# A change to a kernel

A Trainium2 kernel in raw Bass. Each change is traced through the code before it is run; then its result is given, and at the end why.

## The inputs

From the reference program:

~~~python
kernel_name = 'mk_decoder_postln_d1_seqx_r8_f287f1'
~~~

The reference program's inputs, by name, type and shape:

~~~text
x: float32 [32, 64, 128]
ctx_1024: float32 [32, 64, 128]
L0_attn_wq_sem: float32 [128, 64]
L0_attn_wk_sem: float32 [128, 64]
L0_attn_wq_geo: float32 [128, 64]
L0_attn_wk_geo: float32 [128, 64]
L0_attn_wv: float32 [128, 128]
L0_attn_wo: float32 [128, 128]
L0_attn_k_sem_null: float32 [64]
L0_attn_k_geo_null: float32 [64]
L0_attn_v_null: float32 [128]
L0_xattn_Wq: float32 [128, 128]
L0_xattn_bq: float32 [128]
L0_xattn_Wk: float32 [128, 128]
L0_xattn_bk: float32 [128]
L0_xattn_Wv: float32 [128, 128]
L0_xattn_bv: float32 [128]
L0_xattn_Wo: float32 [128, 128]
L0_xattn_bo: float32 [128]
L0_ffn_W1: float32 [8, 128, 512]
L0_ffn_b1: float32 [8, 512]
L0_ffn_W2: float32 [8, 512, 128]
L0_ffn_b2: float32 [8, 128]
L0_ffn_Wr: float32 [128, 8]
L0_ffn_br: float32 [8]
~~~

## The kernel

This version passes the check below. Parts that the changes do not touch are left out, as marked.

~~~python
from contextlib import ExitStack
import numpy as np
import concourse.bass as bass
from concourse import mybir
ALU = mybir.AluOpType
ACT = mybir.ActivationFunctionType
AX = mybir.AxisListType
F32 = mybir.dt.float32
BF16 = mybir.dt.bfloat16
I32 = mybir.dt.int32
U32 = mybir.dt.uint32
P = 128
B, T, D = 32, 64, 128
H, HD = 16, 8
E, F = 8, 512
NT = B * T // P
BPT = P // T
EPS = 1e-5
STRIPS, HPS = 4, 4
FC = F // P
SLOTS = (NT * P + E * (P - 1)) // P
ROW = D + 2
NO_TOKEN = 1 << 20
SCALE = 0.5
RING = 6
GROUPS = NT // 4
PAIR = 2 * (HD + 1)
CONSTS = [("ident", 128), ("cos8", 8), ("sin4", 4), ("strip", 4), ("strip_head", 4), ("head16", 16),
          ("chan8", 8), ("batch_rows", 128), ("batch_tile", 128), ("tap_of", 64),
          ("band", 128), ("batch_ind", 2), ("rev8", 8), ("thresholds", 16), ("before8", 64),
          ("slot_j", SLOTS), ("minus_half", 16), ("causal", T), ("earlier", P)]
COL, _at = {}, 0
for _n, _w in CONSTS:
    COL[_n] = (_at, _at + _w)
    _at += _w
NCONST = _at
class Tile:
    def __init__(self, c, i=None, U=1):
        self.c, self.i, self.U = c, i, U
        self.n = c if i is None else i * U + c
    def __add__(self, k):
        return Tile(self.c + k, self.i, self.U)
    def ring(self, size):
        return self.c % size
    def turn(self, size):
        return self.c // size if self.i is None else self.i * (self.U // size) + self.c // size
def run_steps(eng, step, total, U, tail):
# ... lines 48 to 53 left out
def decoder_layer(nc, a, out):
    with ExitStack() as ctx:
        def sb(name, shape, dt=F32):
            return ctx.enter_context(nc.sbuf_tensor(name, shape, dt))
        def sem(name):
            return ctx.enter_context(nc.semaphore(name))
        rows_dram = nc.dram_tensor("token_rows", (SLOTS * P, ROW), F32, kind="Internal").ap()
        ps = ctx.enter_context(nc.psum_tensor("ps", [P, 8, 512], F32))
        consts = sb("consts", [P, NCONST])
        cb = sb("cb", [P, 128 + 512 + 128 + 128], BF16)
        wqk, wv, wo = sb("wqk", [P, 256]), sb("wv", [P, P]), sb("wo", [P, P])
        xattn_w = sb("xattn_w", [P, 4, P])
        cols = sb("cols", [P, 4])
        vnull_bc, bo_bc = sb("vnull_bc", [16, P]), sb("bo_bc", [P, P])
        wr, br_bc = sb("wr", [P, E]), sb("br_bc", [P, E])
        w1, w2 = sb("w1", [P, E * F]), sb("w2", [P, E * FC * D])
        b1_bc, b2_bc = sb("b1_bc", [P, E * F]), sb("b2_bc", [P, E * D])
        x_all, ctxT = sb("x_all", [P, NT, D]), sb("ctxT", [P, B * T])
        pad_row = sb("pad_row", [P, ROW])
        token_ids = sb("token_ids", [P, NT], I32)
        def const(name, parts=P):
            lo, hi = COL[name]
            return consts[0:parts, lo:hi]
        ident = const("ident")
        ident_b, mask_b, tri_b, ones_b = cb[:, 0:128], cb[:, 128:640], cb[:, 640:768], cb[:, 768:896]
        knull, vnull = sb("knull", [P, H]), sb("vnull", [H, H * (HD + 1)])
        bv_bc, wvo, bvo = sb("bv_bc", [P, P]), sb("wvo", [P, P]), sb("bvo", [P, P])
        xT = sb("xT", [P, 4, P])
        roped, rope_b = sb("roped", [P, 2, 256]), sb("rope_b", [P, 2, 128])
        qkT, q_strips, k4 = sb("qkT", [P, 2, 2 * P]), sb("q_strips", [P, 2, STRIPS, P]), sb("k4", [P, 2, BPT, HPS, T])
        v_blocks = sb("v_blocks", [P, 4, BPT * 8 * PAIR])
        null_s = sb("null_s", [P, 2, H])
        row_max, row_max2 = sb("row_max", [P, 2, H]), sb("row_max2", [P, 2, H])
        probs = sb("probs", [P, 2, H * T + H])
        probsT, nullT = sb("probsT", [P, 2, 8, P]), sb("nullT", [16, 2, P])
        rden, attn, attnT = sb("rden", [P, 2, H]), sb("attn", [P, 2, P]), sb("attnT", [P, 2, P])
# ... lines 90 to 109 left out
        z_token = sb("z_token", [P, RING, 1], I32)
        gxT, hid, gel, gelT = sb("gxT", [P, 2, P]), sb("hid", [P, 2, F]), sb("gel", [P, 2, F]), sb("gelT", [P, 2, F])
        z, z_stats, z_mv, z_rstd = sb("z", [P, 2, D]), sb("z_stats", [P, 2, 6]), sb("z_mv", [P, 2, 2]), sb("z_rstd", [P, 2, 2])
        z_out = sb("z_out", [P, RING, D])
        S = {name: sem(name) for name in """
            consts_in weights_in attn_in x_in0 x_in1 x_in2 x_in3 x_all_in ctxT_in ffn_in ids_in pad_row_in
            bf16_ready slots_empty blocks_clear blocks_zero knull_ready vnull_ready bv_ready wvo_ready bvo_done bvo_ready
            proj_done rope_b_done rope_done v_done qkT_ready null_taken q_ready k4_ready v_ready
            null_done null_sub exp0 exp1 scored0 scored1 used0 used1 max_a0 max_a1 max0 max1 probsT_done0 probsT_done1 probsT_ready
            attn_done attn_r attn_ready attnT_done attnT_ready wo_done wo_used y_ready y_stats y_all_ready
            agg_ready eps_ready rstd_ready x1_ready sums_ready sumT_ready sqk_done sk_ready sq_ready prod_ready
            mean_done m_max m_sub m_exp m_sum m_rec w_ready wt_ready wtok_done wtok_ready wtaps wperm_ready
            cw_done cw_ready circ_ready mix_done y2_ready y2_stats agg2_ready
# ... lines 123 to 128 left out
        x_in = [S[f"x_in{r}"] for r in range(4)]
        def count_first(eng, *values):
            values = [v if isinstance(v, int) else eng.to_reg(v) for v in values]
            eng.wait_ge(S["consts_in"], 16)
            return values if len(values) > 1 else values[0]
        class Experts:
            def __init__(self, eng):
                self.eng = eng
                self.regs = [eng.alloc_register(f"expert{r}") for r in range(RING)]
            def load(self, t):
                self.eng.reg_load(self.regs[t.ring(RING)], e_i[0:1, bass.ds(t.n, 1)])
            def of(self, t):
                return nc.snap(self.regs[t.ring(RING)], min_val=0, max_val=E - 1)
        scored, used, max_a, maxed, exped = ([S[f"{k}{half}"] for half in range(2)] for k in ("scored", "used", "max_a", "max", "exp"))
        probsT_done = [S["probsT_done0"], S["probsT_done1"]]
        gathered = [S[f"gathered{r}"] for r in range(RING)]
        stored = [S[f"out_st{r}"] for r in range(RING)]
        scores_ps = [ps[:, half, :].rearrange("p (h k) -> p h k", k=T) for half in range(2)]
        nullT_ps, wo_ps, null_ps = ps[0:16, 2, 0:P], ps[:, 2, 128:256], ps[:, 3, 0:H]
        probsT_ps = [ps[:, 4 + half, :] for half in range(2)]
        attn_ps, attnT_ps = ps[:, 6, 0:H * (HD + 1)], ps[:, 6, 256:384]
        proj_ps, qkT_ps, v_ps = ps[:, 7, 0:256], ps[:, 7, 0:256], ps[:, 7, 256:512]
        block = ctx.enter_context(nc.Block())
        @block.sync
        def _(sp):
            sp.dma_start(wqk[:, :], a["wqk"]).then_inc(S["attn_in"], 16)
            sp.dma_start(consts[:, :], a["consts"]).then_inc(S["consts_in"], 16)
            def load_x(t):
                if t.i is not None or t.c >= 4:
                    sp.wait_ge(S["v_done"], t.n - 3)
                sp.dma_start(xT[:, t.ring(4), :], a["xT"][:, bass.ds(t.n * P, P)]).then_inc(x_in[t.ring(4)], 16)
            for n in range(4):
                load_x(Tile(n))
            sp.dma_start(wv[:, :], a["wv"]).then_inc(S["attn_in"], 16)
            sp.dma_start(cols[:, :], a["cols"]).then_inc(S["attn_in"], 16)
            sp.dma_start(vnull_bc[:, :], a["v_null"].partition_broadcast(16)).then_inc(S["attn_in"], 16)
            sp.dma_start(wo[:, :], a["wo"]).then_inc(S["attn_in"], 16)
            sp.dma_start(x_all[:, :, :], a["x"].rearrange("(t p) d -> p t d", p=P)).then_inc(S["x_all_in"], 16)
            with sp.Fori(0, NT // 4 - 1) as i:
                for c in range(4, 8):
                    load_x(Tile(c, i, 4))
            def load_rows(t, static):
                r = t.ring(RING)
                if not static or t.c >= RING:
                    sp.wait_ge(S["token_taken"], t.n - (RING - 1))
                sp.dma_start(g_rows[:, r, :], rows_dram[bass.ds(t.n * P, P), :]).then_inc(gathered[r], 16)
            sp.wait_ge(S["scattered"], 16 * NT)
            for n in range(RING):
                load_rows(Tile(n), True)
            n0 = (SLOTS - RING) // RING
            with sp.Fori(0, n0) as i:
                for c in range(RING, 2 * RING):
                    load_rows(Tile(c, i, RING), False)
            for n in range(RING + RING * n0, SLOTS):
                load_rows(Tile(n), True)
        @block.gpsimd
        def _(pool):
# ... lines 186 to 193 left out
            pool.dma_start(rows_dram.rearrange("(j p) r -> p j r", p=P),
                           pad_row[:, :].unsqueeze(1).to_broadcast([P, SLOTS, ROW])).then_inc(S["slots_empty"], 16)
            pool.dma_start(w1[:, :], a["w1"]).then_inc(S["ffn_in"], 16)
            pool.dma_start(w2[:, :], a["w2"]).then_inc(S["ffn_in"], 16)
            pool.dma_start(b1_bc[:, :], a["b1"].partition_broadcast(P)).then_inc(S["ffn_in"], 16)
            pool.dma_start(b2_bc[:, :], a["b2"].partition_broadcast(P)).then_inc(S["ffn_in"], 16)
            pool.wait_ge(S["ids_in"], 16)
            nc.gpsimd.tensor_copy(rows[:, :, D + 1:D + 2].bitcast(I32).squeeze(2), token_ids[:, :])
            def rope_add(t):
                turn = count_first(pool, t.n + 1)
                pool.wait_ge(S["rope_b_done"], turn)
                r = t.ring(2)
                ra = roped[:, r, :].rearrange("p (h c) -> p h c", c=HD)[:, :, 0:4]
                nc.gpsimd.tensor_tensor(ra, ra, rope_b[:, r, :].rearrange("p (h c) -> p h c", c=4), ALU.add).then_inc(S["rope_done"], 1)
            def qk_blocks(t):
                turn = count_first(pool, t.n + 1)
                pool.wait_ge(S["qkT_ready"], turn)
                r = t.ring(2)
                nc.gpsimd.tensor_tensor(q_strips[:, r, :, :], qkT[:, r, 0:P].unsqueeze(1).to_broadcast([P, STRIPS, P]),
                                        const("strip").unsqueeze(2).to_broadcast([P, STRIPS, P]), ALU.mult)
                src = qkT[:, r, P:2 * P].rearrange("p (b k) -> p b k", b=BPT).unsqueeze(2).to_broadcast([P, BPT, HPS, T])
                m = const("strip_head").unsqueeze(1).unsqueeze(3).to_broadcast([P, BPT, HPS, T])
                nc.gpsimd.tensor_tensor(k4[:, r, :, :, :], src, m, ALU.mult).then_inc(S["k4_ready"], 1)
            for n in range(3):
                rope_add(Tile(n))
                qk_blocks(Tile(n))
            rope_add(Tile(3))
            def attn_step(t, static):
                qk_blocks(t + 3)
                if not static or t.c + 4 < NT:
                    rope_add(t + 4)
            run_steps(pool, attn_step, NT - 3, 4, 1)
            def inverse_std(k, mean_var, g, ready, eps_done, done):
                tiles = slice(4 * g, 4 * g + 4)
                pool.wait_ge(S[ready], 4 * g + 4)
                nc.gpsimd.tensor_scalar(var_eps[:, k, tiles], mean_var[:, tiles, 1], EPS, None, ALU.add).then_inc(S[eps_done], 1)
                pool.wait_ge(S[eps_done], g + 1)
                nc.gpsimd.tensor_tensor(rstd[:, k, tiles], var_eps[:, k, tiles], const("minus_half")[:, tiles], ALU.pow).then_inc(S[done], 1)
            for g in range(GROUPS):
                inverse_std(0, mv, g, "agg_ready", "eps_ready", "rstd_ready")
            for g in range(GROUPS):
                inverse_std(1, mv2, g, "agg2_ready", "eps2_ready", "rstd2_ready")
            pool.wait_ge(S["slots_ready"], 1)
            pool.wait_ge(S["gate_ready"], 1)
            pool.wait_ge(S["x2_ready"], NT)
            pool.wait_ge(S["slots_empty"], 16)
            for t in range(NT):
                pool.indirect_dma_start(out=rows_dram, out_offset=bass.IndirectOffsetOnAxis(ap=slots[:, t:t + 1], axis=0),
                                        in_=rows[:, t, :], in_offset=None, bounds_check=SLOTS * P - 1,
                                        oob_is_err=False).then_inc(S["scattered"], 16)
            def finish_tile(t, static):
                r, q = t.ring(2), t.ring(RING)
                pool.wait_ge(S["z_eps"], t.n + 1)
                nc.gpsimd.tensor_tensor(z_rstd[:, r, 1:2], z_rstd[:, r, 0:1], const("minus_half")[:, 0:1], ALU.pow).then_inc(S["z_rs"], 1)
                turn = count_first(pool, t.n + 1)
                pool.wait_ge(S["z_ready"], turn)
                pool.indirect_dma_start(out=out, out_offset=bass.IndirectOffsetOnAxis(ap=z_token[:, q, :].bitcast(U32), axis=0),
                                        in_=z_out[:, q, :], in_offset=None, bounds_check=NT * P - 1,
                                        oob_is_err=False).then_inc(stored[q], 16)
            for n in range(RING):
                finish_tile(Tile(n), True)
# ... lines 255 to 260 left out
            for r in range(RING):
                pool.wait_ge(stored[r], 16 * ((SLOTS - 1 - r) // RING + 1))
        @block.tensor
        def _(pe):
            def project(t):
                pe.wait_ge(x_in[t.ring(4)], (t.turn(4) + 1) * 16)
                if t.i is not None or t.c >= 1:
                    pe.wait_ge(S["v_ready"], t.n)
                nc.tensor.matmul(proj_ps, xT[:, t.ring(4), :], wqk[:, :], start=True, stop=True).then_inc(S["proj_done"], 1)
            def turn_qk(t):
                r = t.ring(2)
                pe.wait_ge(S["rope_done"], t.n + 1)
                nc.tensor.transpose(qkT_ps[:, 0:128], roped[:, r, 0:128], ident)
                nc.tensor.transpose(qkT_ps[:, 128:256], roped[:, r, 128:256], ident)
                for b in range(BPT):
                    for half in range(2):
                        last = nc.tensor.matmul(v_ps[64 * half:64 * half + 64, b * P:(b + 1) * P], xT[:, t.ring(4), b * T:(b + 1) * T],
                                                wv[:, :], start=True, stop=True)
                last.then_inc(S["v_done"], 1)
            def scores(t, half):
                r = t.ring(2)
                if half == 0:
                    pe.wait_ge(S["k4_ready"], t.n + 1)
                if t.i is not None or t.c >= 1:
                    pe.wait_ge(used[half], t.n)
                if half == 0:
                    nc.tensor.matmul(null_ps, qkT[:, r, 0:P], knull[:, :], start=True, stop=True).then_inc(S["null_done"], 1)
                nc.tensor.matmul(ps[:, half, :], ident_b, mask_b, start=True, stop=False, skip_group_check=True)
                for s in range(2):
                    for b in range(BPT):
                        last = nc.tensor.matmul(ps[b * T:(b + 1) * T, half, 256 * s:256 * s + 256],
                                                q_strips[:, r, 2 * half + s, b * T:(b + 1) * T],
                                                k4[:, r, b, :, :], start=False, stop=True, skip_group_check=True)
                last.then_inc(scored[half], 1)
            def turn_probs(t, half):
                r = t.ring(2)
                pe.wait_ge(exped[half], t.n + 1)
                for c in range(4 * half, 4 * half + 4):
                    last = nc.tensor.transpose(probsT_ps[half][:, (c % 4) * P:(c % 4 + 1) * P], probs[:, r, c * P:(c + 1) * P], ident)
                if half == 1:
                    if t.i is not None or t.c >= 2:
                        pe.wait_ge(S["wo_used"], t.n - 1)
                    last = nc.tensor.transpose(nullT_ps, probs[:, r, H * T:H * T + H], ident)
                last.then_inc(probsT_done[half], 1)
            def mix_values(t):
                r = t.ring(2)
                pe.wait_ge(S["probsT_ready"], t.n + 1)
                pe.wait_ge(S["v_ready"], t.n + 1)
                if t.i is not None or t.c >= 1:
                    pe.wait_ge(S["attnT_ready"], t.n)
                nc.tensor.matmul(attn_ps, nullT[:, r, :], vnull[:, :], start=True, stop=False, skip_group_check=True)
                for c in range(8):
                    for b in range(BPT):
                        at = PAIR * (8 * b + c)
                        last = nc.tensor.matmul(ps[b * T:(b + 1) * T, 6, PAIR * c:PAIR * (c + 1)], probsT[:, r, c, b * T:(b + 1) * T],
                                                v_blocks[:, t.ring(4), at:at + PAIR], start=False, stop=True, skip_group_check=True)
                last.then_inc(S["attn_done"], 1)
            def turn_attn(t):
                pe.wait_ge(S["attn_ready"], t.n + 1)
                nc.tensor.transpose(attnT_ps, attn[:, t.ring(2), :], ident).then_inc(S["attnT_done"], 1)
            def project_out(t):
                pe.wait_ge(S["attnT_ready"], t.n + 1)
                nc.tensor.matmul(wo_ps, attnT[:, t.ring(2), :], wo[:, :], start=True, stop=True).then_inc(S["wo_done"], 1)
            pe.wait_ge(S["attn_in"], 16 * 5)
            pe.wait_ge(S["consts_in"], 16)
            project(Tile(0))
            turn_qk(Tile(0))
            pe.wait_ge(S["bf16_ready"], 1)
            pe.wait_ge(S["knull_ready"], 1)
            pe.wait_ge(S["vnull_ready"], 1)
            project(Tile(1))
            turn_qk(Tile(1))
            scores(Tile(0), 0)
            scores(Tile(0), 1)
            project(Tile(2))
            turn_qk(Tile(2))
            project(Tile(3))
            def attn_step(t, static):
                for half in range(2):
                    if not static or t.c + 1 < NT:
                        scores(t + 1, half)
                    turn_probs(t, half)
                if not static or t.c >= 1:
                    turn_attn(t + -1)
                if not static or t.c + 3 < NT:
                    turn_qk(t + 3)
                mix_values(t)
                if not static or t.c >= 1:
                    project_out(t + -1)
                if not static or t.c + 4 < NT:
                    project(t + 4)
            for n in range(4):
                attn_step(Tile(n), True)
            with pe.Fori(0, (NT - 8) // 4) as i:
                for c in range(4, 8):
                    attn_step(Tile(c, i, 4), False)
            for n in range(NT - 4, NT):
                attn_step(Tile(n), True)
            turn_attn(Tile(NT - 1))
            pe.wait_ge(S["wo_used"], NT - 1)
            project_out(Tile(NT - 1))
            pe.wait_ge(S["weights_in"], 64)
            nc.tensor.matmul(ps[:, 1, 0:128], xattn_w[:, 2, :], xattn_w[:, 3, :], start=True, stop=True)
            pe.wait_ge(S["bv_ready"], 1)
            nc.tensor.matmul(ps[:, 1, 128:256], bv_bc[:, :], xattn_w[:, 3, :], start=True, stop=True).then_inc(S["bvo_done"], 1)
            pe.wait_ge(S["ctxT_in"], 16)
            pe.wait_ge(S["wvo_ready"], 1)
            pe.wait_ge(S["bvo_ready"], 1)
            for g in range(GROUPS):
                nc.tensor.matmul(ps[:, 4 + g, :], ident, bvo[:, :].unsqueeze(1).to_broadcast([P, 4, P]), start=True, stop=False, skip_group_check=True)
# ... lines 371 to 382 left out
            pe.wait_ge(S["prod_ready"], 1)
            nc.tensor.matmul(ps[0:B, 3, 0:8], sqk[:, 2, :], const("chan8"), start=True, stop=True).then_inc(S["mean_done"], 1)
            pe.wait_ge(S["wt_ready"], 1)
            nc.tensor.matmul(ps[:, 3, 128:256], const("batch_rows", B), w_tiles[:, :], start=True, stop=True).then_inc(S["wtok_done"], 1)
            for g in range(GROUPS):
                pe.wait_ge(S["cw_ready"], g + 1)
# ... lines 389 to 393 left out
            def router(g):
                pe.wait_ge(S["x2T_ready"], g + 1)
                for t in range(4 * g, 4 * g + 4):
                    last = nc.tensor.matmul(ps[:, 0, t * E:(t + 1) * E], x2T[:, t, :], wr[:, :], start=True, stop=True)
                last.then_inc(S["logits_done"], 1)
# ... lines 399 to 414 left out
            def gxT_ps(r):
                return ps[:, 4 + r, 0:P]
            def y_ps(r):
                return ps[:, 6 + r, 0:D]
            def turn_rows(t):
                pe.wait_ge(gathered[t.ring(RING)], (t.turn(RING) + 1) * 16)
                nc.tensor.transpose(gxT_ps(t.ring(2)), g_rows[:, t.ring(RING), 0:D], ident).then_inc(S["gxT_done"], 1)
# ... lines 422 to 430 left out
            def turn_hidden(t):
                r = t.ring(2)
                pe.wait_ge(S["gel_ready"], t.n + 1)
                for c in range(FC):
                    last = nc.tensor.transpose(ps[:, 2 + r, c * P:(c + 1) * P], gel[:, r, c * P:(c + 1) * P], ident)
                last.then_inc(S["gelT_done"], 1)
# ... lines 437 to 471 left out
        def _(act):
            def copy(o, i):
                return nc.scalar.activation(o, i, ACT.Copy)
            def take_probsT(t, half):
                r = t.ring(2)
                act.wait_ge(probsT_done[half], t.n + 1)
                last = copy(probsT[:, r, 4 * half:4 * half + 4, :].rearrange("p a b -> p (a b)"), probsT_ps[half])
                if half == 1:
                    copy(nullT[:, r, :], nullT_ps).then_inc(S["probsT_ready"], 1)
            def take_attnT(t):
                act.wait_ge(S["attnT_done"], t.n + 1)
                copy(attnT[:, t.ring(2), :], attnT_ps).then_inc(S["attnT_ready"], 1)
            def take_qv(t):
                r = t.ring(2)
                act.wait_ge(S["v_done"], t.n + 1)
                copy(qkT[:, r, :], qkT_ps).then_inc(S["qkT_ready"], 1)
                for half in range(2):
                    rows_h = slice(64 * half, 64 * half + 64)
                    dst = v_blocks[rows_h, t.ring(4), :].rearrange("p (g w) -> p g w", w=PAIR)
                    src = v_ps[rows_h, :].rearrange("p (g w) -> p g w", w=2 * HD)
                    last = copy(dst[:, :, half * (HD + 1):half * (HD + 1) + HD], src[:, :, half * HD:half * HD + HD])
                last.then_inc(S["v_ready"], 1)
            def exponent(t, half):
                cols_h = slice(512 * half, 512 * half + 512 + H * half)
                act.wait_ge(used[half], t.n + 1)
                nc.scalar.activation(probs[:, t.ring(2), cols_h], probs[:, t.ring(2), cols_h], ACT.Exp, scale=SCALE).then_inc(exped[half], 1)
            act.wait_ge(S["blocks_zero"], 1)
            take_qv(Tile(0))
            take_qv(Tile(1))
            exponent(Tile(0), 0)
            exponent(Tile(0), 1)
            take_qv(Tile(2))
            def attn_step(t, static):
                take_probsT(t, 0)
                if not static or t.c + 1 < NT:
                    exponent(t + 1, 0)
                take_probsT(t, 1)
                if not static or t.c >= 1:
                    take_attnT(t + -1)
                if not static or t.c + 3 < NT:
                    take_qv(t + 3)
                if not static or t.c + 1 < NT:
                    exponent(t + 1, 1)
            for n in range(4):
                attn_step(Tile(n), True)
            with act.Fori(0, (NT - 8) // 4) as i:
                for c in range(4, 8):
                    attn_step(Tile(c, i, 4), False)
            for n in range(NT - 4, NT):
                attn_step(Tile(n), True)
            take_attnT(Tile(NT - 1))
            def take_group(target, g, done, ready):
                act.wait_ge(S[done], g + 1)
                copy(target[:, 4 * g:4 * g + 4, :].rearrange("p a b -> p (a b)"), ps[:, 4 + g, :]).then_inc(S[ready], 1)
            for g in range(GROUPS):
                take_group(cw, g, "cw_done", "cw_ready")
            act.wait_ge(S["m_sub"], 1)
# ... lines 529 to 533 left out
            def take_rows(t):
                act.wait_ge(S["gxT_done"], t.n + 1)
                copy(gxT[:, t.ring(2), :], ps[:, 4 + t.ring(2), 0:P]).then_inc(S["gxT_ready"], 1)
            def gelu(t):
                r = t.ring(2)
                act.wait_ge(S["hid_ready"], t.n + 1)
                nc.scalar.activation(gel[:, r, :], hid[:, r, :], ACT.Gelu).then_inc(S["gel_ready"], 1)
            def take_hidden(t):
                r = t.ring(2)
                act.wait_ge(S["gelT_done"], t.n + 1)
                copy(gelT[:, r, :], ps[:, 2 + r, :]).then_inc(S["gelT_ready"], 1)
# ... lines 545 to 548 left out
            def expert_step(t, static):
                take_hidden(t)
                if not static or t.c + 1 < SLOTS:
                    gelu(t + 1)
                if not static or t.c + 3 < SLOTS:
                    take_rows(t + 3)
            run_steps(act, expert_step, SLOTS, RING, 3)
        @block.vector
        def _(dve):
            v = nc.vector
            route_step = [0]
            def chained(ins, name="route"):
                route_step[0] += 1
                ins.then_inc(S["route"], 1)
                dve.wait_ge(S["route"], route_step[0])
            def rope(t):
                r = t.ring(2)
                dve.wait_ge(S["proj_done"], t.n + 1)
                main = proj_ps[:, 0:256].rearrange("p (h c) -> p h c", c=HD)
                ra = roped[:, r, :].rearrange("p (h c) -> p h c", c=HD)
                rb = rope_b[:, r, :].rearrange("p (h c) -> p h c", c=4)
                v.tensor_tensor(ra, main, const("cos8").unsqueeze(1).to_broadcast([P, 2 * H, HD]), ALU.mult)
                for a in (0, 2):
                    last = v.tensor_tensor(rb[:, :, a:a + 2], main[:, :, 2 - a:4 - a],
                                           const("sin4")[:, a:a + 2].unsqueeze(1).to_broadcast([P, 2 * H, 2]), ALU.mult)
                last.then_inc(S["rope_b_done"], 1)
            def take_null(t):
                dve.wait_ge(S["null_done"], t.n + 1)
                v.tensor_copy(null_s[:, t.ring(2), :], null_ps).then_inc(S["null_taken"], 1)
            def subtract_max(t, half):
                r = t.ring(2)
                heads = slice(8 * half, 8 * half + 8)
                dve.wait_ge(scored[half], t.n + 1)
                v.tensor_reduce(row_max[:, r, heads], scores_ps[half], AX.X, ALU.max).then_inc(max_a[half], 1)
                dve.wait_ge(max_a[half], t.n + 1)
                dve.wait_ge(S["null_taken"], t.n + 1)
                v.tensor_tensor(row_max2[:, r, heads], row_max[:, r, heads], null_s[:, r, heads], ALU.max).then_inc(maxed[half], 1)
                dve.wait_ge(maxed[half], t.n + 1)
                if half == 1:
                    v.tensor_tensor(probs[:, r, H * T:H * T + H], null_s[:, r, :], row_max2[:, r, :], ALU.subtract)
                v.tensor_tensor(probs[:, r, 512 * half:512 * half + 512].rearrange("p (h k) -> p h k", k=T), scores_ps[half],
                                row_max2[:, r, heads].unsqueeze(2).to_broadcast([P, 8, T]), ALU.subtract).then_inc(used[half], 1)
            def normalize(t):
                r = t.ring(2)
                heads = attn_ps.rearrange("p (h w) -> p h w", w=HD + 1)
                dve.wait_ge(S["attn_done"], t.n + 1)
                v.reciprocal(rden[:, r, :], heads[:, :, HD]).then_inc(S["attn_r"], 1)
                dve.wait_ge(S["attn_r"], t.n + 1)
                v.tensor_tensor(attn[:, r, :].rearrange("p (h w) -> p h w", w=HD), heads[:, :, 0:HD],
                                rden[:, r, :].unsqueeze(2).to_broadcast([P, H, HD]), ALU.mult).then_inc(S["attn_ready"], 1)
            def residual(t):
                y = y_all[:, bass.ds(t.n, 1), :].squeeze(1)
                dve.wait_ge(S["wo_done"], t.n + 1)
                v.tensor_tensor(y, wo_ps, x_all[:, bass.ds(t.n, 1), :].squeeze(1), ALU.add).then_inc(S["wo_used"], 1)
            def statistics(t):
                turn = count_first(dve, t.n + 1)
                dve.wait_ge(S["wo_used"], turn)
                v.bn_stats(stats[:, bass.ds(t.n, 1), :].squeeze(1), y_all[:, bass.ds(t.n, 1), :].squeeze(1)).then_inc(S["y_all_ready"], 1)
            v.memset(v_blocks[:, :, :], 0.0).then_inc(S["blocks_clear"], 1)
            dve.wait_ge(S["blocks_clear"], 1)
            for half in range(2):
                ones_at = v_blocks[64 * half:64 * half + 64, :, :].rearrange("p r (g w) -> p (r g) w", w=PAIR)[:, :, half * (HD + 1) + HD]
                last = v.memset(ones_at, 1.0)
            last.then_inc(S["blocks_zero"], 1)
            dve.wait_ge(S["consts_in"], 16)
            dve.wait_ge(S["attn_in"], 80)
            v.tensor_copy(ident_b, ident)
            v.tensor_copy(mask_b.rearrange("p (h k) -> p h k", k=T), const("causal").unsqueeze(1).to_broadcast([P, 8, T]))
            v.tensor_copy(tri_b, const("earlier"))
            v.memset(ones_b, 1.0).then_inc(S["bf16_ready"], 1)
            v.tensor_scalar(knull[:, :], const("head16"), cols[:, 0:1], None, ALU.mult).then_inc(S["knull_ready"], 1)
            vnull_h = vnull[:, :].rearrange("p (h w) -> p h w", w=HD + 1)
            v.tensor_tensor(vnull_h[:, :, 0:HD], ident[0:H, 0:H].unsqueeze(2).to_broadcast([H, H, HD]),
                            vnull_bc[:, :].rearrange("p (h w) -> p h w", w=HD), ALU.mult)
            v.tensor_copy(vnull_h[:, :, HD], ident[0:H, 0:H]).then_inc(S["vnull_ready"], 1)
            v.tensor_scalar(bv_bc[:, :], ident, 0.0, cols[:, 3:4], ALU.mult, ALU.add).then_inc(S["bv_ready"], 1)
            rope(Tile(0))
            rope(Tile(1))
            take_null(Tile(0))
            subtract_max(Tile(0), 0)
            subtract_max(Tile(0), 1)
            rope(Tile(2))
            rope(Tile(3))
            dve.wait_ge(S["x_all_in"], 16)
            def attn_step(t, static):
                if not static or t.c >= 1:
                    normalize(t + -1)
                if not static or t.c + 1 < NT:
                    take_null(t + 1)
                    subtract_max(t + 1, 0)
                if not static or t.c >= 2:
                    residual(t + -2)
                if not static or t.c + 1 < NT:
                    subtract_max(t + 1, 1)
                if not static or t.c >= 2:
                    statistics(t + -2)
                if not static or t.c + 4 < NT:
                    rope(t + 4)
            for n in range(4):
                attn_step(Tile(n), True)
            with dve.Fori(0, (NT - 8) // 4) as i:
                for c in range(4, 8):
                    attn_step(Tile(c, i, 4), False)
            def aggregate(st, mean_var, g, ready, done):
                dve.wait_ge(S[ready], 4 * g + 4)
                for t in range(4 * g, 4 * g + 4):
                    v.bn_aggr(mean_var[:, t, :], st[:, t, :]).then_inc(S[done], 1)
            for n in range(NT - 4, NT):
                attn_step(Tile(n), True)
                if n < NT - 1:
                    aggregate(stats, mv, n - (NT - 4), "y_all_ready", "agg_ready")
            normalize(Tile(NT - 1))
            for n in (NT - 2, NT - 1):
                residual(Tile(n))
                statistics(Tile(n))
            aggregate(stats, mv, GROUPS - 1, "y_all_ready", "agg_ready")
            dve.wait_ge(S["weights_in"], 64)
            dve.wait_ge(S["bvo_done"], 1)
            v.tensor_copy(wvo[:, :], ps[:, 1, 0:128]).then_inc(S["wvo_ready"], 1)
            v.tensor_tensor(bvo[:, :], ps[:, 1, 128:256], bo_bc[:, :], ALU.add).then_inc(S["bvo_ready"], 1)
            def normalized(k, mean_var, source, target, t, done):
                v.tensor_scalar(target, source[:, t, :], mean_var[:, t, 0:1], rstd[:, k, t:t + 1],
                                ALU.subtract, ALU.mult).then_inc(S[done], 1)
            for g in range(GROUPS):
                dve.wait_ge(S["rstd_ready"], g + 1)
# ... lines 674 to 679 left out
            v.tensor_copy(sumT[:, 1, :], ps[:, 0, 0:B]).then_inc(S["sumT_ready"], 1)
            v.tensor_scalar(cols[:, 1:3], cols[:, 1:3], float(T), None, ALU.mult).then_inc(S["sk_ready"], 1)
            dve.wait_ge(S["sqk_done"], 1)
            dve.wait_ge(S["sk_ready"], 1)
            v.tensor_scalar(sqk[:, 0, :], ps[:, 2, 0:B], cols[:, 2:3], 1.0 / (H * T), ALU.add, ALU.mult).then_inc(S["sq_ready"], 1)
            dve.wait_ge(S["sq_ready"], 1)
            v.scalar_tensor_tensor(sqk[:, 2, :], ps[:, 2, B:2 * B], cols[:, 1:2], sqk[:, 0, :], ALU.add, ALU.mult).then_inc(S["prod_ready"], 1)
            dve.wait_ge(S["mean_done"], 1)
            mean = ps[0:B, 3, 0:8]
# ... lines 689 to 716 left out
            def second_sum(g):
                dve.wait_ge(S["mix_done"], g + 1)
                tiles = slice(4 * g, 4 * g + 4)
                v.tensor_tensor(y2_all[:, tiles, :], ps[:, 4 + g, :].rearrange("p (t d) -> p t d", d=D), y_all[:, tiles, :],
                                ALU.add).then_inc(S["y2_ready"], 1)
            def second_statistics(g):
                dve.wait_ge(S["y2_ready"], g + 1)
                for t in range(4 * g, 4 * g + 4):
                    v.bn_stats(stats2[:, t, :], y2_all[:, t, :]).then_inc(S["y2_stats"], 1)
# ... lines 726 to 777 left out
            v.tensor_tensor(ge[:, :, :], const("slot_j").unsqueeze(2).to_broadcast([P, SLOTS, E]),
                            end_t[:, :].unsqueeze(1).to_broadcast([P, SLOTS, E]), ALU.is_ge).then_inc(S["ge_ready"], 1)
# ... lines 780 to 802 left out
            def finish(t, static):
                r, q = t.ring(2), t.ring(RING)
                dve.wait_ge(S["z_rs"], t.n + 1)
                v.tensor_scalar(z_out[:, q, :], z[:, r, :], z_mv[:, r, 0:1], z_rstd[:, r, 1:2], ALU.subtract, ALU.mult).then_inc(S["z_ready"], 1)
# ... lines 807 to 838 left out
def shape_constants():
# ... lines 840 to 852 left out
    c["tap_of"] = ((p[:, None, None] - np.arange(8)[None, :, None]) % 8 == np.arange(8)[None, None]).reshape(P, 64)
    c["band"] = (p[:, None] // T == p[None] // T) & ((p[:, None] - p[None]) % T < 8)
    c["batch_ind"] = (p[:, None] // T == np.arange(BPT)[None])
    c["rev8"] = np.broadcast_to(8 - np.arange(8)[None], (P, 8))
    c["thresholds"] = np.broadcast_to(P * np.arange(16)[None], (P, 16))
    c["before8"] = np.broadcast_to((np.arange(8)[None] < np.arange(8)[:, None]).reshape(1, 64), (P, 64))
    c["slot_j"] = np.broadcast_to(np.arange(SLOTS)[None], (P, SLOTS))
    c["minus_half"] = np.full((P, 16), -0.5)
    c["causal"] = np.where(np.arange(T)[None] <= (p % T)[:, None], 0.0, -1e30)
    c["earlier"] = p[:, None] < p[None]
    f32 = np.concatenate([c[n].astype(np.float32) for n, _ in CONSTS], 1)
    ids = (P * np.arange(NT)[None] + p[:, None]).astype(np.int32)
    pad = np.zeros(ROW, np.int32)
    pad[D + 1] = NO_TOKEN
    return f32, ids, pad.view(np.float32)
def kernel(**inputs):
# ... lines 869 to 872 left out
    L = "L0_attn_"
    def headed(geo, sem):
        return np.concatenate([geo.reshape(-1, H, 4), sem.reshape(-1, H, 4)], 2).reshape(-1, P)
    f32, ids, pad = shape_constants()
    A = "L0_xattn_"
    M = "L0_ffn_"
    knull = headed(g[L + "k_geo_null"][None], g[L + "k_sem_null"][None])[0]
# ... lines 880 to 882 left out
        "wqk": np.concatenate([headed(g[L + "wq_geo"], g[L + "wq_sem"]), headed(g[L + "wk_geo"], g[L + "wk_sem"])], 1),
# ... lines 884 to 893 left out
    aps = {k: nc.dram_tensor("in_" + k, v.shape, mybir.dt.from_np(v.dtype), kind="ExternalInput").ap() for k, v in arrays.items()}
    out = nc.dram_tensor("out_0", (B * T, D), F32, kind="ExternalOutput").ap()
# ... lines 896 to 899 left out
~~~

## The check

Each version is built for the chip and then run in the instruction-level simulator with its race detector on. The run must end, and the outputs must be finite and agree with the reference within bounds. A version can fail by a data race, a semaphore race, a deadlock, NaN or inf, wrong values, a read of memory that it has not written, or a refusal by the build. The simulator fills memory that was never written with NaN and refuses most reads of bytes that still belong to an earlier tile. The race detector takes semaphore waits and drains, with what follows from them, as order. Queue order serves between TensorE's matmuls and transposes, except in the row-tile case below; on another engine it does not order a compute instruction's write after an earlier compute instruction's read, whatever the distance. It also counts as data races, when nothing orders them, two engines on one PSUM bank and 32-partition quadrant, reads included; two matmuls from different row tiles of one tiling mode into one bank and quadrant; and two Pool instructions in which different Q7 cores both read or both write the same 16 partitions, the cores being counted from each operand's start partition. A wait on an engine's compute instruction covers its earlier compute instructions. Most reads of SBUF or PSUM bytes last written under another tensor's name are refused, padding included.

## Change 1, to the kernel above

~~~diff
--- before.py
+++ after.py
@@ -28,7 +28,7 @@
 CONSTS = [("ident", 128), ("cos8", 8), ("sin4", 4), ("strip", 4), ("strip_head", 4), ("head16", 16),
           ("chan8", 8), ("batch_rows", 128), ("batch_tile", 128), ("tap_of", 64),
           ("band", 128), ("batch_ind", 2), ("rev8", 8), ("thresholds", 16), ("before8", 64),
-          ("slot_j", SLOTS), ("minus_half", 16), ("causal", T), ("earlier", P)]
+          ("same_pos", T), ("slot_j", SLOTS), ("minus_half", 16), ("causal", T), ("earlier", P)]
 COL, _at = {}, 0
 for _n, _w in CONSTS:
     COL[_n] = (_at, _at + _w)
@@ -60,7 +60,7 @@
         rows_dram = nc.dram_tensor("token_rows", (SLOTS * P, ROW), F32, kind="Internal").ap()
         ps = ctx.enter_context(nc.psum_tensor("ps", [P, 8, 512], F32))
         consts = sb("consts", [P, NCONST])
-        cb = sb("cb", [P, 128 + 512 + 128 + 128], BF16)
+        cb = sb("cb", [P, 2 * P], BF16)
         wqk, wv, wo = sb("wqk", [P, 256]), sb("wv", [P, P]), sb("wo", [P, P])
         xattn_w = sb("xattn_w", [P, 4, P])
         cols = sb("cols", [P, 4])
@@ -75,12 +75,12 @@
             lo, hi = COL[name]
             return consts[0:parts, lo:hi]
         ident = const("ident")
-        ident_b, mask_b, tri_b, ones_b = cb[:, 0:128], cb[:, 128:640], cb[:, 640:768], cb[:, 768:896]
+        tri_b, ones_b = cb[:, 0:P], cb[:, P:2 * P]
         knull, vnull = sb("knull", [P, H]), sb("vnull", [H, H * (HD + 1)])
         bv_bc, wvo, bvo = sb("bv_bc", [P, P]), sb("wvo", [P, P]), sb("bvo", [P, P])
         xT = sb("xT", [P, 4, P])
         roped, rope_b = sb("roped", [P, 2, 256]), sb("rope_b", [P, 2, 128])
-        qkT, q_strips, k4 = sb("qkT", [P, 2, 2 * P]), sb("q_strips", [P, 2, STRIPS, P]), sb("k4", [P, 2, BPT, HPS, T])
+        qkT, q_strips, k4 = sb("qkT", [P, 2, 2 * P]), sb("q_strips", [P, 2, STRIPS, P]), sb("k4", [P, 2, 2, BPT, HPS, T])
         v_blocks = sb("v_blocks", [P, 4, BPT * 8 * PAIR])
         null_s = sb("null_s", [P, 2, H])
         row_max, row_max2 = sb("row_max", [P, 2, H]), sb("row_max2", [P, 2, H])
@@ -113,7 +113,7 @@
         z_out = sb("z_out", [P, RING, D])
         S = {name: sem(name) for name in """
             consts_in weights_in attn_in x_in0 x_in1 x_in2 x_in3 x_all_in ctxT_in ffn_in ids_in pad_row_in
-            bf16_ready slots_empty blocks_clear blocks_zero knull_ready vnull_ready bv_ready wvo_ready bvo_done bvo_ready
+            mask_ready bf16_ready slots_empty blocks_clear blocks_zero knull_ready vnull_ready bv_ready wvo_ready bvo_done bvo_ready
             proj_done rope_b_done rope_done v_done qkT_ready null_taken q_ready k4_ready v_ready
             null_done null_sub exp0 exp1 scored0 scored1 used0 used1 max_a0 max_a1 max0 max1 probsT_done0 probsT_done1 probsT_ready
             attn_done attn_r attn_ready attnT_done attnT_ready wo_done wo_used y_ready y_stats y_all_ready
@@ -144,10 +144,11 @@
         gathered = [S[f"gathered{r}"] for r in range(RING)]
         stored = [S[f"out_st{r}"] for r in range(RING)]
         scores_ps = [ps[:, half, :].rearrange("p (h k) -> p h k", k=T) for half in range(2)]
-        nullT_ps, wo_ps, null_ps = ps[0:16, 2, 0:P], ps[:, 2, 128:256], ps[:, 3, 0:H]
+        nullT_ps, wo_ps = ps[0:16, 2, 0:P], ps[:, 2, 128:256]
         probsT_ps = [ps[:, 4 + half, :] for half in range(2)]
         attn_ps, attnT_ps = ps[:, 6, 0:H * (HD + 1)], ps[:, 6, 256:384]
-        proj_ps, qkT_ps, v_ps = ps[:, 7, 0:256], ps[:, 7, 0:256], ps[:, 7, 256:512]
+        proj_ps, null_ps = ps[:, 3, 0:256], ps[:, 3, 256:256 + H]
+        qkT_ps, v_ps = ps[:, 7, 0:256], ps[:, 7, 256:512]
         block = ctx.enter_context(nc.Block())
         @block.sync
         def _(sp):
@@ -200,20 +201,27 @@
             pool.wait_ge(S["ids_in"], 16)
             nc.gpsimd.tensor_copy(rows[:, :, D + 1:D + 2].bitcast(I32).squeeze(2), token_ids[:, :])
             def rope_add(t):
-                turn = count_first(pool, t.n + 1)
+                turn, blocks = count_first(pool, t.n + 1, t.n * 4)
                 pool.wait_ge(S["rope_b_done"], turn)
+                if t.i is not None or t.c >= 1:
+                    pool.wait_ge(S["k4_ready"], blocks)
                 r = t.ring(2)
                 ra = roped[:, r, :].rearrange("p (h c) -> p h c", c=HD)[:, :, 0:4]
                 nc.gpsimd.tensor_tensor(ra, ra, rope_b[:, r, :].rearrange("p (h c) -> p h c", c=4), ALU.add).then_inc(S["rope_done"], 1)
             def qk_blocks(t):
                 turn = count_first(pool, t.n + 1)
                 pool.wait_ge(S["qkT_ready"], turn)
-                r = t.ring(2)
-                nc.gpsimd.tensor_tensor(q_strips[:, r, :, :], qkT[:, r, 0:P].unsqueeze(1).to_broadcast([P, STRIPS, P]),
-                                        const("strip").unsqueeze(2).to_broadcast([P, STRIPS, P]), ALU.mult)
-                src = qkT[:, r, P:2 * P].rearrange("p (b k) -> p b k", b=BPT).unsqueeze(2).to_broadcast([P, BPT, HPS, T])
-                m = const("strip_head").unsqueeze(1).unsqueeze(3).to_broadcast([P, BPT, HPS, T])
-                nc.gpsimd.tensor_tensor(k4[:, r, :, :, :], src, m, ALU.mult).then_inc(S["k4_ready"], 1)
+                pool.wait_ge(S["rope_done"], turn)
+                r = t.ring(2)
+                for half in range(2):
+                    rows_h = slice(64 * half, 64 * half + 64)
+                    strips = slice(2 * half, 2 * half + 2)
+                    nc.gpsimd.tensor_tensor(q_strips[rows_h, r, strips, :], qkT[rows_h, r, 0:P].unsqueeze(1).to_broadcast([64, 2, P]),
+                                            const("strip")[rows_h, strips].unsqueeze(2).to_broadcast([64, 2, P]), ALU.mult).then_inc(S["k4_ready"], 1)
+                    src = qkT[rows_h, r, P:2 * P].rearrange("p (b k) -> p b k", b=BPT).unsqueeze(2).to_broadcast([64, BPT, HPS, T])
+                    m = const("strip_head")[rows_h, :].unsqueeze(1).unsqueeze(3).to_broadcast([64, BPT, HPS, T])
+                    nc.gpsimd.tensor_tensor(k4[rows_h, r, half, :, :, :], src, m, ALU.mult).then_inc(S["k4_ready"], 1)
+            pool.wait_ge(S["mask_ready"], 1)
             for n in range(3):
                 rope_add(Tile(n))
                 qk_blocks(Tile(n))
@@ -229,6 +237,7 @@
                 nc.gpsimd.tensor_scalar(var_eps[:, k, tiles], mean_var[:, tiles, 1], EPS, None, ALU.add).then_inc(S[eps_done], 1)
                 pool.wait_ge(S[eps_done], g + 1)
                 nc.gpsimd.tensor_tensor(rstd[:, k, tiles], var_eps[:, k, tiles], const("minus_half")[:, tiles], ALU.pow).then_inc(S[done], 1)
+            pool.wait_ge(S["k4_ready"], 4 * NT)
             for g in range(GROUPS):
                 inverse_std(0, mv, g, "agg_ready", "eps_ready", "rstd_ready")
             for g in range(GROUPS):
@@ -264,12 +273,14 @@
         def _(pe):
             def project(t):
                 pe.wait_ge(x_in[t.ring(4)], (t.turn(4) + 1) * 16)
+                if t.i is not None or t.c >= 2:
+                    pe.wait_ge(S["null_taken"], 1 if t.i is None and t.c == 2 else t.n - 2)
+                nc.tensor.matmul(proj_ps, xT[:, t.ring(4), :], wqk[:, :], start=True, stop=True).then_inc(S["proj_done"], 1)
+            def turn_qk(t):
+                r = t.ring(2)
+                pe.wait_ge(S["rope_done"], t.n + 1)
                 if t.i is not None or t.c >= 1:
                     pe.wait_ge(S["v_ready"], t.n)
-                nc.tensor.matmul(proj_ps, xT[:, t.ring(4), :], wqk[:, :], start=True, stop=True).then_inc(S["proj_done"], 1)
-            def turn_qk(t):
-                r = t.ring(2)
-                pe.wait_ge(S["rope_done"], t.n + 1)
                 nc.tensor.transpose(qkT_ps[:, 0:128], roped[:, r, 0:128], ident)
                 nc.tensor.transpose(qkT_ps[:, 128:256], roped[:, r, 128:256], ident)
                 for b in range(BPT):
@@ -280,26 +291,28 @@
             def scores(t, half):
                 r = t.ring(2)
                 if half == 0:
-                    pe.wait_ge(S["k4_ready"], t.n + 1)
+                    pe.wait_ge(S["k4_ready"], (t + 1).n * 4)
                 if t.i is not None or t.c >= 1:
                     pe.wait_ge(used[half], t.n)
-                if half == 0:
-                    nc.tensor.matmul(null_ps, qkT[:, r, 0:P], knull[:, :], start=True, stop=True).then_inc(S["null_done"], 1)
-                nc.tensor.matmul(ps[:, half, :], ident_b, mask_b, start=True, stop=False, skip_group_check=True)
                 for s in range(2):
                     for b in range(BPT):
                         last = nc.tensor.matmul(ps[b * T:(b + 1) * T, half, 256 * s:256 * s + 256],
                                                 q_strips[:, r, 2 * half + s, b * T:(b + 1) * T],
-                                                k4[:, r, b, :, :], start=False, stop=True, skip_group_check=True)
+                                                k4[:, r, half, b, :, :], start=True, stop=True)
                 last.then_inc(scored[half], 1)
+                if half == 0:
+                    pe.wait_ge(S["rope_b_done"], t.n + 3 if t.i is not None else 2 if t.c == 0 else min(t.c + 3, NT))
+                    nc.tensor.matmul(null_ps, qkT[:, r, 0:P], knull[:, :], start=True, stop=True).then_inc(S["null_done"], 1)
             def turn_probs(t, half):
                 r = t.ring(2)
                 pe.wait_ge(exped[half], t.n + 1)
+                if half == 0 and (t.i is not None or t.c >= 1):
+                    pe.wait_ge(S["probsT_ready"], t.n)
                 for c in range(4 * half, 4 * half + 4):
                     last = nc.tensor.transpose(probsT_ps[half][:, (c % 4) * P:(c % 4 + 1) * P], probs[:, r, c * P:(c + 1) * P], ident)
                 if half == 1:
-                    if t.i is not None or t.c >= 2:
-                        pe.wait_ge(S["wo_used"], t.n - 1)
+                    if t.i is not None or t.c >= 3:
+                        pe.wait_ge(S["wo_used"], t.n - 2)
                     last = nc.tensor.transpose(nullT_ps, probs[:, r, H * T:H * T + H], ident)
                 last.then_inc(probsT_done[half], 1)
             def mix_values(t):
@@ -318,8 +331,9 @@
             def turn_attn(t):
                 pe.wait_ge(S["attn_ready"], t.n + 1)
                 nc.tensor.transpose(attnT_ps, attn[:, t.ring(2), :], ident).then_inc(S["attnT_done"], 1)
-            def project_out(t):
+            def project_out(t, read):
                 pe.wait_ge(S["attnT_ready"], t.n + 1)
+                pe.wait_ge(S["probsT_ready"], read.n + 1)
                 nc.tensor.matmul(wo_ps, attnT[:, t.ring(2), :], wo[:, :], start=True, stop=True).then_inc(S["wo_done"], 1)
             pe.wait_ge(S["attn_in"], 16 * 5)
             pe.wait_ge(S["consts_in"], 16)
@@ -336,17 +350,20 @@
             turn_qk(Tile(2))
             project(Tile(3))
             def attn_step(t, static):
-                for half in range(2):
-                    if not static or t.c + 1 < NT:
-                        scores(t + 1, half)
-                    turn_probs(t, half)
+                if not static or t.c + 1 < NT:
+                    scores(t + 1, 0)
+                if not static or t.c >= 2:
+                    turn_attn(t + -2)
+                turn_probs(t, 0)
+                if not static or t.c + 1 < NT:
+                    scores(t + 1, 1)
+                turn_probs(t, 1)
                 if not static or t.c >= 1:
-                    turn_attn(t + -1)
+                    mix_values(t + -1)
                 if not static or t.c + 3 < NT:
                     turn_qk(t + 3)
-                mix_values(t)
-                if not static or t.c >= 1:
-                    project_out(t + -1)
+                if not static or t.c >= 2:
+                    project_out(t + -2, t)
                 if not static or t.c + 4 < NT:
                     project(t + 4)
             for n in range(4):
@@ -356,9 +373,13 @@
                     attn_step(Tile(c, i, 4), False)
             for n in range(NT - 4, NT):
                 attn_step(Tile(n), True)
+            turn_attn(Tile(NT - 2))
+            mix_values(Tile(NT - 1))
+            pe.wait_ge(S["wo_used"], NT - 2)
+            project_out(Tile(NT - 2), Tile(NT - 1))
             turn_attn(Tile(NT - 1))
             pe.wait_ge(S["wo_used"], NT - 1)
-            project_out(Tile(NT - 1))
+            project_out(Tile(NT - 1), Tile(NT - 1))
             pe.wait_ge(S["weights_in"], 64)
             nc.tensor.matmul(ps[:, 1, 0:128], xattn_w[:, 2, :], xattn_w[:, 3, :], start=True, stop=True)
             pe.wait_ge(S["bv_ready"], 1)
@@ -502,12 +523,12 @@
             exponent(Tile(0), 1)
             take_qv(Tile(2))
             def attn_step(t, static):
+                if not static or t.c >= 2:
+                    take_attnT(t + -2)
                 take_probsT(t, 0)
                 if not static or t.c + 1 < NT:
                     exponent(t + 1, 0)
                 take_probsT(t, 1)
-                if not static or t.c >= 1:
-                    take_attnT(t + -1)
                 if not static or t.c + 3 < NT:
                     take_qv(t + 3)
                 if not static or t.c + 1 < NT:
@@ -519,6 +540,7 @@
                     attn_step(Tile(c, i, 4), False)
             for n in range(NT - 4, NT):
                 attn_step(Tile(n), True)
+            take_attnT(Tile(NT - 2))
             take_attnT(Tile(NT - 1))
             def take_group(target, g, done, ready):
                 act.wait_ge(S[done], g + 1)
@@ -612,8 +634,13 @@
             last.then_inc(S["blocks_zero"], 1)
             dve.wait_ge(S["consts_in"], 16)
             dve.wait_ge(S["attn_in"], 80)
-            v.tensor_copy(ident_b, ident)
-            v.tensor_copy(mask_b.rearrange("p (h k) -> p h k", k=T), const("causal").unsqueeze(1).to_broadcast([P, 8, T]))
+            for half in range(2):
+                other = slice(64 - 64 * half, 128 - 64 * half)
+                v.tensor_copy(k4[other, :, half, :, :, :].rearrange("p r b h k -> p r (b h) k"),
+                              const("causal")[other, :].unsqueeze(1).unsqueeze(1).to_broadcast([64, 2, BPT * HPS, T]))
+                last = v.tensor_copy(q_strips[other, :, 2 * half:2 * half + 2, :].rearrange("p r s (b k) -> p r (s b) k", k=T),
+                                     const("same_pos")[other, :].unsqueeze(1).unsqueeze(1).to_broadcast([64, 2, 2 * BPT, T]))
+            last.then_inc(S["mask_ready"], 1)
             v.tensor_copy(tri_b, const("earlier"))
             v.memset(ones_b, 1.0).then_inc(S["bf16_ready"], 1)
             v.tensor_scalar(knull[:, :], const("head16"), cols[:, 0:1], None, ALU.mult).then_inc(S["knull_ready"], 1)
@@ -628,22 +655,20 @@
             subtract_max(Tile(0), 0)
             subtract_max(Tile(0), 1)
             rope(Tile(2))
-            rope(Tile(3))
             dve.wait_ge(S["x_all_in"], 16)
             def attn_step(t, static):
-                if not static or t.c >= 1:
-                    normalize(t + -1)
+                if not static or t.c + 3 < NT:
+                    rope(t + 3)
+                if not static or t.c >= 3:
+                    residual(t + -3)
                 if not static or t.c + 1 < NT:
                     take_null(t + 1)
                     subtract_max(t + 1, 0)
-                if not static or t.c >= 2:
-                    residual(t + -2)
-                if not static or t.c + 1 < NT:
                     subtract_max(t + 1, 1)
-                if not static or t.c >= 2:
-                    statistics(t + -2)
-                if not static or t.c + 4 < NT:
-                    rope(t + 4)
+                if not static or t.c >= 3:
+                    statistics(t + -3)
+                if not static or t.c >= 1:
+                    normalize(t + -1)
             for n in range(4):
                 attn_step(Tile(n), True)
             with dve.Fori(0, (NT - 8) // 4) as i:
@@ -657,6 +682,8 @@
                 attn_step(Tile(n), True)
                 if n < NT - 1:
                     aggregate(stats, mv, n - (NT - 4), "y_all_ready", "agg_ready")
+            residual(Tile(NT - 3))
+            statistics(Tile(NT - 3))
             normalize(Tile(NT - 1))
             for n in (NT - 2, NT - 1):
                 residual(Tile(n))
@@ -856,6 +883,7 @@
     c["rev8"] = np.broadcast_to(8 - np.arange(8)[None], (P, 8))
     c["thresholds"] = np.broadcast_to(P * np.arange(16)[None], (P, 16))
     c["before8"] = np.broadcast_to((np.arange(8)[None] < np.arange(8)[:, None]).reshape(1, 64), (P, 64))
+    c["same_pos"] = p[:, None] % T == np.arange(T)[None]
     c["slot_j"] = np.broadcast_to(np.arange(SLOTS)[None], (P, SLOTS))
     c["minus_half"] = np.full((P, 16), -0.5)
     c["causal"] = np.where(np.arange(T)[None] <= (p % T)[:, None], 0.0, -1e30)
~~~

### Trace

1. The diff, in order.
- CONSTS gains `same_pos` (64 columns). `cb` shrinks to 256 bf16; `ident_b` and `mask_b` go. `k4` gains a half dimension (+4096 B per partition).
- Semaphore `mask_ready` is added. `proj_ps` and `null_ps` share bank 3; `qkT_ps` and `v_ps` keep bank 7.
- Pool: `rope_add` waits on `k4_ready`. `qk_blocks` becomes four 64-row instructions, each +1 on `k4_ready`. There are waits on `mask_ready` and on the final `k4_ready`.
- PE: waits of `project`, `turn_qk`, `scores`, `turn_probs`, `project_out`; the mask matmul goes; the step is reordered so attention mixing runs a tile later.
- ACT: `take_attnT(t-2)` leads the step.
- DVE: mask fills; step reordered, residual one tile later; epilogue extended.
- Host: `same_pos` values.

2. Constants and space. `f32` is concatenated by name and COL is rebuilt, so all offsets follow. Net growth is 4096 + 256 - 1280 = 3072 B; the total cannot be formed, because declarations are left out. No printed line still uses `ident_b` or `mask_b`.

3. Does the mask still arrive? For half 0, DVE fills partitions 64..127 of `k4[:, :, 0]` with `causal`, and of strips 0,1 with `same_pos`; Pool fills 0..63. For half 1 the sides swap. Both ring slots are filled. The product over the mask rows is sum_p [p%64==i]*causal[p,k] = causal[i,k], one row per i. Heads 8*half+4*s+h sit on channels 64*half+32*s+8*h by `headed`, so strips 0,1 need only rows 0..63 and strips 2,3 rows 64..127. The `strip` values are among left-out `shape_constants` lines; the printed head layout agrees. Shapes: [64,2,8,64] for k4, [64,2,4,64] for q_strips; both match. No unwritten byte enters a matmul.

4. Order of the mask fill: `last.then_inc(S["mask_ready"], 1)` follows all four copies, Pool waits for it before its loop, and PE waits for Pool's `k4_ready`. DVE reaches the fill after `consts_in`, `attn_in` and its own clears, none of which needs this Pool wait. Closed.

5. Do Q7 cores clash? A 64-row instruction starting at 64 gives partition 64 to core 0, while a 128-row one gives it to core 4. The Trainium skill says consecutive Pool instructions are no barrier between cores. `rope_add(0)` follows only a full-height copy. `qk_blocks(0)` waits `rope_done` 1; `rope_add(1)` waits `k4_ready` 4; `rope_add(3)` waits 12; in the middle `rope_add(8)` waits 32, which is all blocks of tiles 0..7. After tile 15, `pool.wait_ge(S["k4_ready"], 4 * NT)` = 64 precedes `inverse_std`. Halves 0 and 1 touch disjoint partitions, with the same cores for both products of one half. All operands are SBUF and start together.

6. Rings of q_strips, k4, qkT. `qk_blocks(t)` needs `qkT_ready` t+1, hence `v_done` t+1, from `turn_qk(t)`, which PE issues after `scores(t-2)` and its null matmul (scores(0) precedes turn_qk(2); in step t scores(t+1) precedes turn_qk(t+3)). ACT overwriting qkT for t+2 follows `rope_done` t+3, whose `rope_add` waited for `k4_ready` 4(t+2). PE's `(t + 1).n * 4` is 4, 8, ..., 64. Closed.

7. Bank 3. PE writes proj0, proj1, null0, proj2, proj3, then null(t+1), proj(t+4) per step.
- proj1 follows turn_qk(0), whose `rope_done` 1 implies rope(0).
- null0 waits `rope_b_done` 2; proj2 waits `null_taken` 1; proj3 has rope(2) through turn_qk(2).
- null1 waits 4, meaning rope(3); proj4 waits `null_taken` 2. Step 7: null8 waits 11, proj11 having been last; proj11's successor proj(11+1)... the step-7 projection is proj11 itself.

8. Step 7 restated: proj10 was issued in step 6, null8 waits `rope_b_done` 8+3 = 11, that is rope(10); proj11 then waits `null_taken` 9, that is take_null(8). At the end null14 and null15 wait 16, since min caps at NT, and proj15 was last. No PE write meets a DVE read there.

9. Bank 7: `turn_qk(t)` waits `v_ready` t, so ACT has read tile t-1. Banks 0 and 1: `used[half]` still guards. With the mask matmul gone, each score matmul has `start=True` and nothing accumulates; the clearing of bits by s=1 leaves data, as the skill's PSUM page states.

10. Banks 4 and 5: could `turn_probs(t,0)` overwrite unread probsT now that `mix_values` is later? The new wait `probsT_ready` t covers both ACT copies of t-1.

11. Bank 2. PE order in step t: nullT(t), wo(t-2). nullT(t) waits `wo_used` t-2, that is residual(t-3), and wo(t-3) was the last one. wo(t-2) waits `probsT_ready` t+1, that is ACT's copy of nullT(t). First trips: nullT0..2 have no earlier wo; nullT3 waits 1. Last: wo13 in step 15, then `wo_used` 14 before wo14 and 15 before wo15. ACT and DVE therefore never read the bank together.

12. Bank 6. Step t: turn_attn(t-2), mix(t-1). turn_attn(t-2) has normalize(t-2) by `attn_ready` and take_attnT(t-3) by mix(t-2)'s wait. mix(t-1) waits `attnT_ready` t-1. The transpose precedes the opening `start=True` matmul, so it does not clear bits inside the accumulation. Epilogue: turn_attn(14), mix(15) waits 15, served by ACT's added `take_attnT(Tile(NT - 2))`.

13. SBUF rings moved by the delay. probsT: take_probsT(t) follows step t's transposes, issued after mix(t-2) in step t-1. v_blocks ring 4: take_qv(t) follows turn_qk(t) in step t-3, where mix(t-4) is issued just before it. attn: normalize(t) follows mix(t), after turn_attn(t-2). attnT: take_attnT(t) follows turn_attn(t) in step t+2, after project_out(t-2). null_s and row_max: PE's scores(t,1) waited for `used` of t-1 before null(t+1), so DVE's own reuse is ordered.

14. Deadlock, step t=7. PE null8 needs rope(10): DVE step 7 opens with it, after normalize(5), fed by mix(5) of PE step 6. turn_attn(5) needs normalize(5). ACT exponent(8,0) needs subtract_max(8,0), behind residual(4), fed by PE step 6. scores(8,1) and turn_probs(7,1) need step-6 exponents. mix(6) needs take_attnT(5), first in ACT step 7. turn_qk(10) needs rope_add(10), which needs qk_blocks(9), from take_qv(9) in ACT step 6. project_out(5) needs take_probsT(7,1), reachable. proj11 needs take_null(8), already possible. DVE ends with normalize(6), after mix(6). First steps guard by `t.c`. Last: residual(13) uses wo13 of PE step 15, normalize(15) uses mix(15); aggregates at n=12..14 need `y_all_ready` 4, 8, 12, and statistics(11) ran in step 14. No cycle.

15. After attention, banks 1 and 4..7 are rewritten only after `wo_used` 15 or `wvo_ready`/`bvo_ready`, which follow the last DVE and ACT reads. `pool` unpacks two values from `count_first`, which returns a list for two; inside the loop, one more register per call is a builder strain.

16. Weighing. No fault survives. The riskiest new access is the null matmul into bank 3 beside `proj_ps`, closed by the `rope_b_done` wait and by `null_taken` in `project`. Residual doubt lies in unseen `strip` values and register use. The forecast is a pass.

Verdict before the run: it passes the check (chance of passing: 87 in 100).

### Result

The version passed the check.

## Why change 1 passed

A near version failed with a data race:

~~~text
RaceCondition: Serialization hazard (Pool instruction with Q7 core 0 reading SBUF partitions 64-79 then Pool instruction with Q7 core 4 reading SBUF partitions 64-79): the earlier instruction is Pool instruction #98 and engine Pool is only synchronized with Pool instructions through #94 when the current instruction issues; two Q7 cores both reading, or both writing, the same 16 SBUF partitions at the same time can corrupt data and hang the Pool engine (seen on trn2 hardware). Make the Pool engine wait for the earlier instruction's completion before it issues the current one.
Earlier instruction:
[cut]
~~~

From that version to this one:

~~~diff
--- before.py
+++ after.py
@@ -238,4 +238,5 @@
                 pool.wait_ge(S[eps_done], g + 1)
                 nc.gpsimd.tensor_tensor(rstd[:, k, tiles], var_eps[:, k, tiles], const("minus_half")[:, tiles], ALU.pow).then_inc(S[done], 1)
+            pool.wait_ge(S["k4_ready"], 4 * NT)
             for g in range(GROUPS):
                 inverse_std(0, mv, g, "agg_ready", "eps_ready", "rstd_ready")
~~~

The weakest place is where Pool goes from 64-row to full-height instructions. Under the cores-from-start-partition count, `qk_blocks` with `rows_h` starting at 64 puts partitions 64-79 on core 0; a full-height instruction puts them on core 4. The message states the deciding rule: two cores both reading, or both writing, the same 16 partitions need a completion wait between them.

Inside the tile sequence, `pool.wait_ge(S["rope_done"], turn)` and the `blocks` wait on `k4_ready` provide it. After `qk_blocks(Tile 15)` no further `rope_add` runs, so nothing covers its four instructions. `inverse_std` first waits for `agg_ready` at 4, which DVE reaches after `attn_step(12)`; that step needs the scores of tile 13, so `k4_ready` of only 56.

`pool.wait_ge(S["k4_ready"], 4 * NT)`, 64, closes the gap, and it is the only line by which the near version differs. The near version's message has core 0 reading 64-79 at #98, then core 4, with Pool synchronized only through #94. Likely #98 is a half-1 product of tile 15 and the later one the first `tensor_scalar` of `inverse_std`; the text naming them is cut. The original kernel's blocks were full height, so each partition kept one core.

On a chip. No chip run of this version is shown, and a pass in the simulator leaves that open.

The trace in hindsight. Step 5 decided it: it followed the cores and quoted the final wait of 64. Step 7 says "proj11 having been last"; the last projection before null8 is proj10, as step 8 corrects. Step 14 says "scores(8,1) and turn_probs(7,1) need step-6 exponents"; `scores(8,1)` waits for `used[1]` at 8, from `subtract_max(7,1)`, and only `turn_probs(7,1)` needs an exponent. No cycle follows from either. Step 3 rested on left-out `strip` values and step 15 left register use open; the pass settles both for the check. Step 5 also ran past Pool lines that are left out, before the `tensor_copy`. Step 16 ranked the bank 3 access riskiest; the near version broke at the place step 5 closed.

To carry over. When Pool instructions are split to start at partition 64, check every passage between them and full-height Pool instructions, the one after the last tile included, for a wait on the earlier one's completion.
